# A change to a kernel

A Trainium2 kernel in raw Bass. Each change is traced through the code before it is run; then its result is given, and at the end why.

## The inputs

From the reference program:

~~~python
kernel_name = 'mk_adaln_d2_jaxref_r8_0a8568'
~~~

The reference program's inputs, by name, type and shape:

~~~text
L0_attn_x: float32 [8, 512, 128]
L0_attn_ddlerp_w: float32 [128, 128]
L0_attn_mix_r: float32 [128]
L0_attn_mix_k: float32 [128]
L0_attn_mix_v: float32 [128]
L0_attn_mix_g: float32 [128]
L0_attn_mix_w: float32 [128]
L0_attn_r_w: float32 [128, 128]
L0_attn_k_w: float32 [128, 128]
L0_attn_v_w: float32 [128, 128]
L0_attn_g_w: float32 [128, 128]
L0_attn_w_w: float32 [128, 128]
L0_attn_out_w: float32 [128, 128]
L0_attn_gn_weight: float32 [128]
L0_attn_gn_bias: float32 [128]
L0_ffn_ln_scale: float32 [128]
L0_ffn_ln_bias: float32 [128]
L0_ffn_gate_w: float32 [8, 128]
L0_ffn_Wg: float32 [8, 128, 256]
L0_ffn_Wu: float32 [8, 128, 256]
L0_ffn_Wd: float32 [8, 256, 128]
L0_ffn_sWg: float32 [128, 256]
L0_ffn_sWu: float32 [128, 256]
L0_ffn_sWd: float32 [256, 128]
L0_c: float32 [8, 128]
L0_wmod: float32 [128, 768]
L1_attn_pos_emb: float32 [1024, 128]
L1_attn_global_memory: float32 [1, 64, 128]
L1_attn_conv_w: float32 [128, 128, 4]
L1_attn_conv_b: float32 [128]
L1_attn_gate_w: float32 [256, 128]
L1_attn_gate_b: float32 [128]
L1_attn_out_w: float32 [128, 128]
L1_attn_out_b: float32 [128]
L1_ffn_Wgate: float32 [128, 8]
L1_ffn_bgate: float32 [8]
L1_ffn_W1: float32 [8, 128, 256]
L1_ffn_b1: float32 [8, 256]
L1_ffn_W2: float32 [8, 128, 256]
L1_ffn_b2: float32 [8, 256]
L1_ffn_Wg: float32 [8, 256, 256]
L1_ffn_bg: float32 [8, 256]
L1_ffn_Wl: float32 [8, 256, 256]
L1_ffn_bl: float32 [8, 256]
L1_ffn_W3: float32 [8, 256, 128]
L1_ffn_b3: float32 [8, 128]
L1_c: float32 [8, 128]
L1_wmod: float32 [128, 768]
~~~

## The kernel

This version passes the check below. Parts that the changes do not touch are left out, as marked.

~~~python
from contextlib import ExitStack
import concourse.bass as bass
from concourse import mybir
F32 = mybir.dt.float32
I32 = mybir.dt.int32
U32 = mybir.dt.uint32
ALU = mybir.AluOpType
ACT = mybir.ActivationFunctionType
AX = mybir.AxisListType.X
P = 128
NB, T = 8, 512
NT = T // P
H, DH = 16, 8
E, F = 8, 256
# ... lines 15 to 27 left out
LN_EPS, GN_EPS, ROUTE_EPS = 1e-5, 0.00064, 1e-5
# ... lines 29 to 39 left out
def build(nc, io):
    nc.disable_value_cache = True
    with ExitStack() as ctx:
# ... lines 43 to 46 left out
        psum = ctx.enter_context(nc.psum_tensor("bank", [P, 8, 512], F32))
        bank = [psum[:, i, :] for i in range(8)]
# ... lines 49 to 81 left out
        X = x[:, :, :]
# ... lines 83 to 85 left out
        pays = sb("pay", [P, 2, NT, ROW]), sb("pay1", [P, 2, NT, ROW])
        h2s = tuple(pay[:, 0, :, 0:P] for pay in pays)
# ... lines 88 to 144 left out
        srt, ex = sb("srt", [P, NT, E]), sb("ex", [P, NT, E])
        idx = sb("idx", [P, NT, E], U32)
        idxf = sb("idxf", [P, NT, E])
        rsm = sb("rsm", [P, 6, NT])
        oh = sb("oh", [P, 2, NT, E])
        msum = sb("msum", [P, NT, E])
        base = sb("base", [P, NT + 1, E])
        pos = sb("pos", [P, NT, E])
        slotf = sb("slotf", [P, 2, NT])
        slotss = sb("slot", [P, 2, NT], U32), sb("slot1", [P, 2, NT], U32)
        dcur = sb("dcur", [P, 2, NT])
        tnb = sb("tnb", [1, 3, E])
        tnbi = sb("tnbi", [1, E], I32)
        tcmp = region[0:1, 6:8, :].rearrange("p a n -> p (a n)")[:, 0:MAXB * E].rearrange("p (j e) -> p j e", e=E)
        tf = sb("tf", [1, 4, MAXB])
        tab = sb("tab", [1, 2, MAXB], I32)
        padrow = sb("padrow", [1, E], I32)
        recg = hh[:, 0, :]
        nrm = hh[:, 1, :].rearrange("p (l w t h c) -> p l w t h c", l=2, w=2, t=2, c=DH)
        maxl = wam[:, 5:9, :]
        values_g = sb("values_g", [P, NHG, HG * (QD + DH)])
        ones_g = sb("ones_g", [P, HG * (QD + DH)])
        values_l = region[:, 12:15, :].rearrange("p a n -> p (a n)")[:, 0:NT * H * (2 * DH + 1)].rearrange("p (t h c) -> p t h c", t=NT, h=H // 2)
        mask4, mask32 = sb("mask4", [P, HG]), sb("mask32", [P, QD])
        negmask, anymask = sb("negmask", [P, HG]), sb("anymask", [P, 1])
        pick_g, pick_l = sb("pick_g", [P, HG, P]), sb("pick_l", [P, WIN])
        recl = sb("recl", [P, 2, H])
        names = ("settled prep_q load_w load_w2 load_x stored silu_c mod_mm mod_ev mod_done mod_st load_m prep_v "
                 "ln1_st ln1_rs a_xh1 a_tr a_hT a_d a_dd a_t a_A a_v a_vS a_r a_rS a_k a_kS a_z a_tz a_dec a_g "
                 "a_tg a_gs st_v ld_u0 ld_u1 ld_u2 a_kv a_scan a_pr a_acc a_sq a_gn a_on a_onT a_y1 a_owg a_swg a_y a_proj a_x "
                 "ln2_st ln2_rs a_xh2 a_h2 a_hb a_st3 a_rs3 a_h2p a_h2T a_lg r0 r_sorted r_exp "
                 "b_uv b_su b_a b_y b_acc b_x c_x0 st_x0 st_x1 st_xf load_f load_k load_bias load_a load_b0 load_d f_x pad load_b "
                 "m_tab q_m q_p q_f scattered pay_free copied "
                 "c_xh1 c_tr c_hT c_xT c_conv c_comp c_gaug_t c_gaug c_gm c_xm c_va_t c_va "
                 "load_s c_S c_al c_mx c_max_t c_neg c_E c_exp c_pv0 c_pv1 c_rec c_ng "
                 "c_nl c_ntr c_nev c_gate c_tm c_dl c_mix c_oT c_owg "
                 "c_proj c_x c_xh2 c_h2p c_h2T c_lg r1 r1d r1x r1t r1w "
                 "c_h2").split()
        M_NAMES = "ld00 ld01 ld10 ld11 sc00 sc01 sc10 sc11 tin xT up s z tz zT dn s2 g o to oT out yb y".split()
        names += [f"load_y{b}" for b in range(NB // 2)]
        names += ["m_" + n for n in M_NAMES]
        class Semaphores(dict):
            def __missing__(self, name):
                assert name in names, name
# ... lines 189 to 195 stand in the diff
                return bank[6]
            return bank[4] if b < LAST - 1 else bank[b - LAST + 1]
        def h2_bank(b):
            return bank[5] if b < LAST - 1 else bank[b - LAST + 3]
        def pay_of(layer, b):
            return pays[b % 2]
        def slot_of(layer, b):
            return slotss[b % 2]
        def h2_of(layer, b):
            return h2s[b % 2]
        block = ctx.enter_context(nc.Block())
        def bc(ap, n, axis):
            ap = ap.unsqueeze(axis)
            shape = list(ap.shape)
            shape[axis] = n
            return ap.to_broadcast(shape)
        loads = [(consts[:, :], io["consts"]), (vecs[:, :], io["vecs"]), (cT[:, :, :], io["cT"]),
                 (wmod[:, :, :], io["wmod"]), (wa0[:, :, :], io["wa0"]), (gate0[:, :], io["gate0"]),
                 (gatec[:, 1, :], io["gate1"]), (rbias[:, 1, :], io["bgate"].partition_broadcast(P)),
                 (wsh[:, :], io["wsh"]), (wshd[:, :, :], io["wshd"])]
        loads_later = [(w0uv[:, :, :], io["w0uv"]),
                 (w0d[:, :, :, :], io["w0d"]),
                 (posT[:, :], io["posT"]), (convw[:, :, :], io["convw"]), (gtT[:, G:2 * G], io["gmT"]),
                 (gwT[:, :, :], io["gwT"]), (wo1[:, :], io["wo1"]), (outb[:, :], io["outb"].squeeze(0).partition_broadcast(P)),
                 (w12[:, :, :], io["w12"]), (w1d[:, :, :, :], io["w1d"]),
                 (io["slots"][E * CAP:E * CAP + E * P, :], io["padrows"][E * P:2 * E * P, :])]
        rows_of = lambda ap: ap.rearrange("b (t p) d -> b p t d", p=P)
        xsrc, xres = rows_of(io["x"]), rows_of(io["xres"])
        yres = io["y"][0:YPAD, :].rearrange("(b t p k) d -> b p t k d", b=NB, t=NT, k=2)
        xall = region[:, NB:2 * NB, :].rearrange("p b (t d) -> p b t d", t=NT)
        gball = w0d[:, 4:8, :, :].rearrange("p a c n -> p (a c) n")
        yall = wgl[:, :, :, :].rearrange("p b c (t d) -> p b (c t d)", d=P).rearrange("p b (t k d) -> p b t k d", t=NT, k=2)
        xout = io["out"].rearrange("b (t p) d -> b p t d", p=P)
        SCAT = 2 * NT * 16
        TAB_STEPS, Q_STEPS, MOD_STEPS = 17, 12, 6
        SCALE = float(DH) ** -0.5
        SG, SL = NT * NHG, 2 * NHG
        UNITS = SG + SL
        UNIT_BANK = ((6, 7), (4, 6))
        S_STEPS, E_STEPS, PV_STEPS, REC_STEPS, NEG_STEPS, VA_STEPS = 32, 32, 8, 5, 5, 5
# ... lines 236 to 250 left out
        def ok(b):
            return 0 <= b < NB
# ... lines 253 to 255 left out
        def experts_from(engine, l, g, h, halves):
            n = (g - l * PASSES) * 2 * HB + h * HB
            ap = tab[0:1, 1, n:n + halves * HB] if isinstance(n, int) else tab[0:1, 1, bass.ds(n, halves * HB)]
            ex = nc.values_load_multi_w_load_instructions(ap, engines=[engine], min_val=0, max_val=E - 1,
                                                          skip_runtime_bounds_check_because="the table's second row is the expert's number cut at E - 1")[1]
            return [ex[q * HB:(q + 1) * HB] for q in range(halves)]
# ... lines 262 to 444 left out
                sp.wait_ge(S["c_h2"], (t - 1) * 2 + 2)
                settled(sp)
                sp.dma_start(mrow[:, M_SB:M_CB + 1, :].rearrange("p k d -> p (k d)"),
                             io["mods"][1, t, M_SB * P:(M_CB + 1) * P].partition_broadcast(P)).then_inc(S["load_s"], 16)
                sp.wait_ge(S["c_xh2"], t * 4 + 4)
                settled(sp)
                sp.dma_start(xres_of(t), X).then_inc(S["st_x1"], 16)
                sp.wait_ge(S["st_x1"], t * 16 + 16)
                settled(sp)
            attention_rows(step, tail)
            sp.wait_ge(S["q_f"], 2 * NB * Q_STEPS)
            blocks(1, "load_bias", [(bgl[:, :, :], io["bgl"].partition_broadcast(P)), (b3, io["b3"].partition_broadcast(P)),
                       (gball, io["mods"][1, :, M_GB * P:(M_GB + 1) * P].partition_broadcast(P))]
                      + [(xall[:, b, :, :], xres[b]) for b in range(NB)])
            all_scattered(1)
            for b in range(NB):
                sp.dma_start(yall[:, b, :, :, :], yres[b]).then_inc(S[y_loaded(b)[0]], 16)
            for b in range(NB):
                sp.wait_ge(S["f_x"], b * 3 + 3)
                sp.dma_start(xout[b], xall[:, b, :, :]).then_inc(S["stored"], 16)
            sp.wait_ge(S["stored"], NB * 16)
        Xf = X.rearrange("p t d -> p (t d)")
        @block.vector
        def _(v):
            V = nc.vector
            def ln_stats(src, s, b, stats=stats, mv=mv):
                for t in range(NT):
                    V.bn_stats(stats[:, t, :], src[:, t, :]).then_inc(S[s], 1)
                v.wait_ge(S[s], b * 8 + 4)
                settled(v)
                for t in range(NT):
                    V.bn_aggr(mv[:, t, :], stats[:, t, :]).then_inc(S[s], 1)
                v.wait_ge(S[s], b * 8 + 8)
            def router(layer, b, eps, half):
                s = S[f"r{layer}"]
                n = [0]
                def link(ins, wait=True):
                    n[0] += 1
                    ins.then_inc(s, 1)
# ... lines 484 to 491 stand in the diff
                v.wait_ge(S["a_lg" if layer == 0 else "c_lg"], b + 1)
                if layer == 0:
                    v.wait_ge(S["a_rs3"], 2 * b + 2)
                    link(V.tensor_tensor(lg[:, :, :], ps, bc(rstd3, E, 2), ALU.mult))
                    link(V.tensor_tensor(lg[:, :, :], lg[:, :, :], bc(rbias[:, 0, :], NT, 1), ALU.add))
                else:
                    link(V.tensor_tensor(lg[:, :, :], ps, bc(rbias[:, 1, :], NT, 1), ALU.add))
                settled(v)
                for t in range(NT):
                    link(V.max(srt[:, t, :], lg[:, t, :]), wait=t == NT - 1)
                settled(v)
                for t in range(NT):
                    link(V.max_index(idx[:, t, :], srt[:, t, :], lg[:, t, :]), wait=t == NT - 1)
                V.tensor_tensor(ex[:, :, :], srt[:, :, :], bc(srt[:, :, 0], E, 2), ALU.subtract).then_inc(S["r_sorted"], 1)
                link(V.tensor_copy(idxf[:, :, :], idx[:, :, :]))
# ... lines 507 to 513 stand in the diff
                link(V.scalar_tensor_tensor(out=rsm[:, 1, :], in0=rsm[:, 0, :], scalar=eps, in1=ex[:, :, 1],
                                            op0=ALU.mult, op1=ALU.add))
                link(V.tensor_scalar(rsm[:, 1, :], rsm[:, 1, :], 1.0, None, ALU.add))
                link(V.reciprocal(rsm[:, 2, :], rsm[:, 1, :]))
                link(V.tensor_tensor(rsm[:, 3, :], rsm[:, 2, :], ex[:, :, 1], ALU.mult))
                link(V.tensor_copy(pay_of(layer, b)[:, :, :, P].rearrange("p k t -> p k t"), rsm[:, 2:4, :]))
            def place(layer, b):
                s = S["q_f"]
                n = [0]
                def link(ins):
                    n[0] += 1
                    ins.then_inc(s, 1)
                    v.wait_ge(s, (b + layer * NB) * Q_STEPS + n[0])
                ranks = route_bank(layer, b)[:, 64:64 + NT * E].rearrange("p (t e) -> p t e", e=E)
                totals = route_bank(layer, b)[:, 128:128 + NT * E].rearrange("p (t e) -> p t e", e=E)
                link(V.tensor_copy(pay_of(layer, b)[:, :, :, P + 1].bitcast(U32), dcur[:, :, :]))
                link(V.tensor_scalar(dcur[:, :, :], dcur[:, :, :], 2.0 * T, None, ALU.add))
                v.wait_ge(S["q_p"], b + layer * NB + 1)
                for t in range(NT):
                    link(V.tensor_tensor(base[:, t + 1, :], base[:, t, :], totals[:, t, :], ALU.add))
                link(V.tensor_tensor(pos[:, :, :], ranks, base[:, 0:NT, :], ALU.add))
                link(V.tensor_copy(base[:, 0, :], base[:, NT, :]))
                for k in range(2):
                    link(V.tensor_tensor(oh[:, k, :, :], oh[:, k, :, :], pos[:, :, :], ALU.mult))
                link(V.tensor_reduce(slotf[:, :, :].rearrange("p k t -> p (k t)"), oh[:, :, :, :].rearrange("p k t e -> p (k t) e"),
                                     axis=AX, op=ALU.add))
                assert n[0] + 1 == Q_STEPS
                link(V.tensor_copy(slot_of(layer, b)[:, :, :], slotf[:, :, :]))
            def start_counts():
                V.tensor_copy(base[:, 0, :], consts[:, C_BASE:C_BASE + E]).then_inc(S["prep_q"], 1)
                V.tensor_copy(dcur[:, :, :].rearrange("p k t -> p (k t)"), consts[:, C_DST:C_DST + 2 * NT]).then_inc(S["prep_q"], 1)
            def tables(layer):
                s = S["m_tab"]
                n = [0]
                def link(ins):
                    n[0] += 1
                    ins.then_inc(s, 1)
                    v.wait_ge(s, layer * TAB_STEPS + n[0])
                blk = consts[0:1, C_BLK:C_BLK + MAXB]
                nbf, cum, one = tnb[:, 0, :], tnb[:, 1, :], tnb[:, 2, :]
# ... lines 554 to 556 left out
                link(V.tensor_scalar(tnbi[:, :], nbf, P - 1.0, None, ALU.add))
# ... lines 558 to 560 left out
                link(V.tensor_tensor_scan(out=cum, data0=one, data1=nbf, initial=0.0, op0=ALU.mult, op1=ALU.add))
                link(V.tensor_tensor(tcmp, bc(blk, E, 2), bc(cum, MAXB, 1), ALU.is_ge))
                link(V.tensor_reduce(ej, tcmp, axis=AX, op=ALU.add))
                link(V.tensor_tensor(tcmp, tcmp, bc(nbf, MAXB, 1), ALU.mult))
                link(V.tensor_reduce(sj, tcmp, axis=AX, op=ALU.add))
                link(V.tensor_tensor(sj, blk, sj, ALU.subtract))
                link(V.tensor_scalar(sj, sj, float(P), None, ALU.mult))
                link(V.scalar_tensor_tensor(out=rj, in0=ej, scalar=float(CAP), in1=sj, op0=ALU.mult, op1=ALU.add))
# ... lines 569 to 571 left out
                assert n[0] == TAB_STEPS
            def experts(l):
                def m(x):
                    return S["m_" + x]
                def first(h):
                    for k in range(HB):
                        n = g * 2 * HB + h * HB + k
                        if l == 1:
# ... lines 580 to 582 left out
                            V.tensor_tensor(bS[:, k, :], bank[k][:, :], b12[:, bass.ds(ex_of[h][k], 1), :].squeeze(1), ALU.add).then_inc(m("s"), 1)
# ... lines 584 to 588 left out
                def second(h):
                    v.wait_ge(S["load_bias"], 32)
                    for k in range(HB + 1):
                        n = g * 2 * HB + h * HB + k
                        if k < HB:
                            v.wait_ge(m("dn"), n - L1 + 1)
                            V.tensor_tensor(bS[:, k, :], bank[k][:, :], bgl[:, bass.ds(ex_of[h][k], 1), :].squeeze(1), ALU.add).then_inc(m("s2"), 1)
# ... lines 596 to 598 left out
                def last(h):
                    for k in range(HB):
                        n = g * 2 * HB + h * HB + k
                        v.wait_ge(m("out"), g * 2 * HB + (h + 1) * HB)
                        V.tensor_tensor(bYb[:, k, :], bank[7][:, k * P:(k + 1) * P], b3[:, bass.ds(ex_of[h][k], 1), :].squeeze(1), ALU.add).then_inc(m("yb"), 1)
# ... lines 604 to 630 left out
            def add_experts(b, sem_, X, gate, yin=yin):
                y = yin[:, :, 0, :]
                V.tensor_tensor(y, y, yin[:, :, 1, :], ALU.add).then_inc(S[sem_], 1)
# ... lines 634 to 636 left out
                V.tensor_tensor(X, X, y, ALU.add).then_inc(S[sem_], 1)
# ... lines 638 to 658 left out
            V.tensor_scalar(modT[:, :, 1:4:2, :], mT[:, :, 1:4:2, :], 1.0, None, ALU.add).then_inc(S["mod_ev"], 1)
# ... lines 660 to 663 left out
            V.tensor_scalar(mods[:, :, M_CB, :], mods[:, :, M_CB, :], 1.0, None, ALU.add).then_inc(S["mod_done"], 1)
# ... lines 665 to 670 left out
            for k in (M_GA, M_GB):
                V.scalar_tensor_tensor(out=mods[:, :, k, :], in0=msg[:, :, k, :], scalar=-1.0, in1=mab[:, :, k, :], op0=ALU.add,
# ... lines 673 to 682 left out
            def lerp(b):
# ... lines 684 to 687 left out
                V.scalar_tensor_tensor(out=eT, in0=tT, scalar=1.0, in1=dT, op0=ALU.add,
                                       op1=ALU.mult).then_inc(S["a_A"], 1)
                v.wait_ge(S["a_A"], 2 * b + 1)
                V.scalar_tensor_tensor(out=aT_, in0=eT, scalar=0.5, in1=hs, op0=ALU.mult,
                                       op1=ALU.add).then_inc(S["a_A"], 1)
            def gate(b):
# ... lines 694 to 696 left out
                V.scalar_tensor_tensor(out=gss[b % 2], in0=tg, scalar=1.0, in1=bank[3][:, :], op0=ALU.add,
                                       op1=ALU.mult).then_inc(S["a_gs"], 1)
            def unit(b, j):
# ... lines 700 to 708 left out
                V.tensor_tensor_scan(out=vrow[:, j, :], data0=decs[b % 2], data1=bank[1], initial=0.0,
                                     op0=ALU.mult, op1=ALU.add).then_inc(S["a_scan"], 1)
            def head_variance(b):
                n = [0]
                def link(ins):
                    n[0] += 1
                    ins.then_inc(S["a_gn"], 1)
                    if n[0] < 4:
                        v.wait_ge(S["a_gn"], b * 16 + n[0])
                gv, gy = gnr[:, 0, :], gnr[:, 1, :]
                v.wait_ge(S["a_sq"], 2 * b + 2)
                link(V.tensor_reduce(gv, sq.rearrange("p (a c) -> p a c", c=DH), axis=AX, op=ALU.add))
                link(V.tensor_scalar(gv, gv, 1.0 / DH, GN_EPS, ALU.mult, ALU.add))
                link(V.tensor_scalar(gy.bitcast(I32), gv.bitcast(I32), 1, None, ALU.logical_shift_right))
                link(V.tensor_scalar(gy.bitcast(I32), gy.bitcast(I32), -1.0, float(RSQRT_MAGIC), ALU.mult, ALU.add))
            def head_norm(b):
                v.wait_ge(S["a_gn"], b * 16 + 16)
                if b:
                    v.wait_ge(S["a_onT"], b)
                V.tensor_tensor(on.rearrange("p t (h c) -> p (t h) c", c=DH),
                                accS.rearrange("p (a c) -> p a c", c=DH), bc(gnr[:, 1, :], DH, 2), ALU.mult).then_inc(S["a_on"], 1)
            def stats_second(b):
                v.wait_ge(S["a_x"], b + 1)
                if b:
                    v.wait_ge(S["ln2_rs"], 4 * b)
                ln_stats(Xs[b % 2], "ln2_st", b)
            def stats_third(b):
                v.wait_ge(S["a_h2"], b + 1)
                if b:
                    v.wait_ge(S["a_rs3"], 2 * b)
                ln_stats(h2_of(0, b), "a_st3", b, stats3, mv3)
            def shared_product(b, c):
                v.wait_ge(S["b_uv"], b * 2 * FC + 2 * c + 2)
                if b:
                    v.wait_ge(S["b_y"], b)
                V.tensor_tensor(a_sb[:, c, :], s_sb[:, c, :], bank[0][:, :], ALU.mult).then_inc(S["b_a"], 1)
            def step(i):
                n, m, a, b, c = i + 3, i + 2, i + 1, i - 1, i - 2
                if ok(i):
                    unit(i, 0)
                if ok(c):
                    router(0, c, ROUTE_EPS, 0)
                if ok(i):
                    unit(i, 1)
                if ok(b):
                    head_norm(b)
                if ok(c):
                    shared_product(c, 0)
                if ok(i):
                    unit(i, 2)
                    unit(i, 3)
                    unit(i, 4)
                    unit(i, 5)
                if ok(c):
                    router(0, c, ROUTE_EPS, 1)
                if ok(a):
                    gate(a)
                if ok(m):
                    shift(m)
                if ok(b):
                    stats_second(b)
                if ok(i):
                    unit(i, 6)
                    unit(i, 7)
                if ok(c):
                    place(0, c)
                    shared_product(c, 1)
                if ok(n):
                    stats_first(n)
                if ok(m):
                    lerp(m)
                if ok(b):
                    stats_third(b)
                if ok(i):
                    head_variance(i)
            recurrent_rows(step)
            tables(0)
            start_counts()
            v.wait_ge(S["prep_q"], 4)
            experts(0)
            def add_front(b):
                v.wait_ge(S["load_f"], 48 * b + 48)
                add_experts(b, "c_x0", xf, mgb)
            def stats_front(b):
                ln_stats(xf, "ln1_st", b + NB, statsf, mvf)
            def positions(b, p):
                v.wait_ge(S["c_hT"], b + 1)
                V.tensor_tensor(xTs[p], xTs[p], posT[:, :], ALU.add).then_inc(S["c_xT"], 1)
            def global_keys(b, p):
                v.wait_ge(S["c_comp"], b + 1)
                V.tensor_tensor(gmk[p], bc(gtT[:, :], HG, 1), bc(mask4[:, :], 2 * G, 2), ALU.mult).then_inc(S["c_gm"], 1)
            def max_global(b, t):
                v.wait_ge(S["c_S"], scores_before(b, t + 1))
                for g in range(NHG):
                    V.tensor_reduce(maxg[:, t, g * QD:g * QD + HG], bank[g].rearrange("p (h k) -> p h k", h=HG),
                                    axis=AX, op=ALU.max).then_inc(S["c_mx"], 1)
            def max_local(b, l):
                v.wait_ge(S["c_S"], local_scores_before(b, l + 1))
                for g in range(NHG):
                    V.tensor_reduce(maxl[:, 2 * l:2 * l + 2, g * QD:g * QD + HG], bank[g].rearrange("p (t h k) -> p t h k", t=2, h=HG),
                                    axis=AX, op=ALU.max).then_inc(S["c_mx"], 1)
            def norm_global(b, p):
                for r in (HG - 2, HG - 1):
                    v.wait_ge(S[f"c_pv{r % 2}"], pv_count(b, r))
                V.reciprocal(recg, bank[7]).then_inc(S["c_rec"], 1)
                v.wait_ge(S["c_rec"], b * REC_STEPS + 1)
                V.tensor_tensor(lgT[p][:, 0, :], bank[6], recg, ALU.mult).then_inc(S["c_ng"], 1)
            def norm_local(b, l, t):
# ... lines 817 to 821 left out
                V.reciprocal(rec, pv[:, :, :, 2 * DH]).then_inc(S["c_rec"], 1)
# ... lines 823 to 827 left out
            def mix(b, p):
                v.wait_ge(S["c_tm"], b + 1)
                v.wait_ge(S["c_dl"], b + 1)
                V.scalar_tensor_tensor(out=eT, in0=tT, scalar=1.0, in1=dT, op0=ALU.add,
                                       op1=ALU.mult).then_inc(S["c_mix"], 1)
                v.wait_ge(S["c_mix"], b + 1)
                V.scalar_tensor_tensor(out=oT, in0=eT, scalar=0.5, in1=lgT[p][:, 0, :], op0=ALU.mult,
                                       op1=ALU.add).then_inc(S["c_oT"], 1)
            def residual(b):
                v.wait_ge(S["c_owg"], 3 * b + 3)
                v.wait_ge(S["c_proj"], b + 1)
                V.tensor_tensor(Xf, Xf, bank[4], ALU.add).then_inc(S["c_x"], 1)
                v.wait_ge(S["c_x"], b + 1)
                ln_stats(X, "ln2_st", b + NB)
            def modulate(b):
# ... lines 843 to 848 left out
                V.tensor_tensor(h2, h2, bc(mrow[:, M_SB, :], NT, 1), ALU.add).then_inc(S["c_h2"], 1)
            def step(i):
# ... lines 851 to 857 left out
                if ok(d):
                    router(1, d, 0.0, 0)
                if ok(i):
                    max_local(i, 1)
                if ok(d):
                    router(1, d, 0.0, 1)
# ... lines 864 to 890 left out
            def tail(t):
                norm_local(t, 1, 1)
                modulate(t - 1)
                router(1, t - 2, 0.0, 0)
                router(1, t - 2, 0.0, 1)
# ... lines 896 to 898 left out
                router(1, t - 1, 0.0, 0)
                router(1, t - 1, 0.0, 1)
                place(1, t - 1)
                modulate(t)
                router(1, t, 0.0, 0)
                router(1, t, 0.0, 1)
# ... lines 905 to 907 left out
            V.tensor_reduce(mask4[:, :], headmask.rearrange("p (g r) -> p r g", r=HG), axis=AX, op=ALU.max).then_inc(S["prep_v"], 1)
            V.tensor_reduce(mask32[:, :], ident.rearrange("p (g x) -> p x g", x=QD), axis=AX, op=ALU.max).then_inc(S["prep_v"], 1)
# ... lines 910 to 916 left out
            V.tensor_reduce(anymask[:, :], mask32[:, 0:HG], axis=AX, op=ALU.max).then_inc(S["prep_v"], 1)
# ... lines 918 to 928 left out
        def _(p):
            G_ = nc.gpsimd
            def ln_scale(s_stats, s_rs, b, veps=veps, mv=mv, rstd=rstd, earlier=0):
                p.wait_ge(S[s_stats], 8 * (b + earlier) + 8)
                settled(p)
                G_.tensor_scalar(veps[:, :], mv[:, :, 1], LN_EPS, None, ALU.add).then_inc(S[s_rs], 1)
# ... lines 935 to 937 left out
            def ln_scale_less(s_stats, s_n, b, veps, mv, rstd, nb):
# ... lines 939 to 942 left out
                G_.tensor_scalar(veps[:, :], mv[:, :, 1], LN_EPS, None, ALU.add).then_inc(S[s_n], 1)
# ... lines 944 to 955 left out
            def scatter(l, b, k):
# ... lines 957 to 962 left out
                for t in range(NT):
                    p.indirect_dma_start(io["slots"], bass.IndirectOffsetOnAxis(ap=slot_of(l, b)[:, k, t:t + 1], axis=0),
                                         pay_of(l, b)[:, k, t, :], None).then_inc(S["scattered"], 16)
# ... lines 966 to 968 left out
            def results(l):
                def body(g, i, par, last):
                    for h in range(2):
                        for k in range(HB):
                            p.wait_ge(S["m_y"], g * 2 * HB + h * HB + k + 2)
                            settled(p)
                            p.indirect_dma_start(io["y"], bass.IndirectOffsetOnAxis(ap=xins[par][:, h, k, P + 1:P + 2].bitcast(U32), axis=0),
# ... lines 976 to 983 left out
            def decay(a):
                p.wait_ge(S["a_tz"], a + 1)
                settled(p)
                G_.tensor_scalar(decs[a % 2], decs[a % 2], 1.0, DECAY, ALU.add, ALU.mult).then_inc(S["a_dec"], 1)
# ... lines 988 to 1002 left out
            def head_rsqrt(b):
                n = [4]
                def link(ins):
                    n[0] += 1
                    ins.then_inc(S["a_gn"], 1)
                    p.wait_ge(S["a_gn"], b * 16 + n[0])
                gv, gy, ga_ = gnr[:, 0, :], gnr[:, 1, :], gnr[:, 2, :]
                p.wait_ge(S["a_gn"], b * 16 + 4)
                for _ in range(3):
                    link(G_.tensor_tensor(ga_, gy, gy, ALU.mult))
                    link(G_.tensor_tensor(ga_, ga_, gv, ALU.mult))
                    link(G_.tensor_scalar(ga_, ga_, -0.5, 1.5, ALU.mult, ALU.add))
# ... lines 1015 to 1069 left out
            def gated_out(b):
# ... lines 1071 to 1074 left out
                G_.tensor_tensor(X, X, bc(obg[:, :], NT, 1), ALU.add).then_inc(S["c_owg"], 1)
# ... lines 1076 to 1112 left out
        def _(a):
            A = nc.scalar
            a.wait_ge(S["load_w"], 16 * len(loads))
            for l in range(2):
                A.activation(siluc[:, l, :], cT[:, l, :], ACT.Silu).then_inc(S["silu_c"], 1)
# ... lines 1118 to 1123 left out
            def second_copy(l, b):
                a.wait_ge(S["c_h2"], 2 * b + 2)
                A.activation(pay_of(l, b)[:, 1, :, 0:P], h2_of(l, b), ACT.Copy).then_inc(S["copied"], 1)
            def normalise(src, dst, rstd, nb, s):
                for t in range(NT):
                    ins = A.activation(dst[:, t, :], src[:, t, :], ACT.Identity, scale=rstd[:, t:t + 1], bias=nb[:, t:t + 1])
# ... lines 1130 to 1140 left out
            def modulate_first(b):
# ... lines 1142 to 1145 left out
                A.activation(hT[:, 1:T + 1], bank[2][:, :], ACT.Identity, scale=col(0, 1, b), bias=col(0, 0, b)).then_inc(S["a_hT"], 1)
            def decide(b):
                a.wait_ge(S["a_dd"], b + 1)
                A.activation(tT, bank[3][:, :], ACT.Tanh).then_inc(S["a_t"], 1)
                a.wait_ge(S["a_t"], 2 * b + 1)
                A.activation(tT, tT, ACT.Tanh, scale=0.5).then_inc(S["a_t"], 1)
            def value(b):
                a.wait_ge(S["a_v"], b + 1)
                if b:
                    a.wait_ge(S["st_v"], 32 * b)
                A.activation(vS, bank[2][:, :], ACT.Copy).then_inc(S["a_vS"], 1)
            def reception(b):
                a.wait_ge(S["a_r"], b + 1)
                A.activation(rS, bank[3][:, :], ACT.Copy).then_inc(S["a_rS"], 1)
            def key(b):
                a.wait_ge(S["a_k"], b + 1)
                if b >= 2:
                    a.wait_ge(S["a_scan"], (b - 1) * DH)
                A.activation(kSs[b % 2], bank[2][:, :], ACT.Copy).then_inc(S["a_kS"], 1)
            def key_bank(b):
                a.wait_ge(S["a_kS"], 2 * b + 1)
                if b:
                    a.wait_ge(S["a_scan"], b * DH)
                A.activation(bank[4], kSs[b % 2], ACT.Copy).then_inc(S["a_kS"], 1)
            def decay(b):
                a.wait_ge(S["a_z"], b + 1)
                if b >= 2:
                    a.wait_ge(S["a_scan"], (b - 1) * DH)
                A.activation(decs[b % 2], bank[2][:, :], ACT.Tanh, scale=0.5).then_inc(S["a_tz"], 1)
            def gate_tanh(b):
                a.wait_ge(S["a_g"], b + 1)
                if b:
                    a.wait_ge(S["a_gs"], b)
                A.activation(tg, bank[3][:, :], ACT.Tanh, scale=0.5).then_inc(S["a_tg"], 1)
            def squares(b):
                a.wait_ge(S["a_acc"], (b + 1) * DH)
                if b:
                    a.wait_ge(S["a_on"], b)
                A.activation(sq, bank[7][:, :], ACT.Square).then_inc(S["a_sq"], 1)
                A.activation(accS, bank[7][:, :], ACT.Copy).then_inc(S["a_sq"], 1)
            def silu(c, k):
                a.wait_ge(S["b_uv"], c * 2 * FC + 2 * k + 1)
# ... lines 1188 to 1194 stand in the diff
                    a.wait_ge(S["a_proj"], b)
                A.activation(y1, bank[5][:, :], ACT.Identity, scale=gnv[:, 0:1], bias=gnv[:, 1:2]).then_inc(S["a_y1"], 1)
            def attended(b):
                a.wait_ge(S["a_proj"], b + 1)
                A.activation(Xs[b % 2].rearrange("p t d -> p (t d)"), bank[5][:, :], ACT.Copy).then_inc(S["a_x"], 1)
            def shared(c):
                a.wait_ge(S["b_y"], c + 1)
                A.activation(Xs[c % 2].rearrange("p t d -> p (t d)"), bank[0][:, :], ACT.Copy).then_inc(S["b_x"], 1)
            def modulate_second(b):
                a.wait_ge(S["a_h2p"], b + 1)
                if b:
                    a.wait_ge(S["b_uv"], b * 2 * FC)
                    a.wait_ge(S["a_lg"], b)
                A.activation(h2T, bank[5][:, :], ACT.Identity, scale=col(0, 3, b), bias=col(0, 2, b)).then_inc(S["a_h2T"], 1)
            def routed_rows(b):
                a.wait_ge(S["a_hb"], b + 1)
                a.wait_ge(S["pay_free"], max(1, b))
                src = bank[5].rearrange("p (t d) -> p t d", t=NT)
                A.activation(h2_of(0, b), src, ACT.Copy).then_inc(S["a_h2"], 1)
            def routed_again(b):
                src = bank[5].rearrange("p (t d) -> p t d", t=NT)
                A.activation(pay_of(0, b)[:, 1, :, 0:P], src, ACT.Copy).then_inc(S["copied"], 1)
            def step(i):
                n, m, a, b, c = i + 3, i + 2, i + 1, i - 1, i - 2
                if ok(a):
                    value(a)
                if ok(c):
                    silu(c, 0)
                if ok(a):
                    reception(a)
                if ok(b):
                    scale_heads(b)
                if ok(a):
                    key(a)
                    decay(a)
                    gate_tanh(a)
                if ok(c):
                    router_exp(c)
                if ok(m):
                    modulate_first(m)
# ... lines 1235 to 1255 left out
            def experts(l):
# ... lines 1257 to 1260 left out
                def inputs_T(h):
                    a.wait_ge(m("tin"), 2 * g + h + 1)
                    A.activation(bxT[:, h % 2, :], bank[4][:, :], ACT.Copy).then_inc(m("xT"), 1)
                def turned(h, k, s_in, s_out):
                    a.wait_ge(m(s_in), num(h, k) + 1 - (L1 if s_in == "to" else 0))
                    A.activation(bT[:, k, :], bank[5 + k % 2][:, 0:2 * P], ACT.Copy).then_inc(m(s_out), 1)
                def gate(h, k):
                    if l == 0:
                        a.wait_ge(m("up"), num(h, k) + 1)
                        A.activation(bG[:, k, :], bank[k][:, 0:F], ACT.Silu).then_inc(m("g"), 1)
                    else:
                        a.wait_ge(m("s2"), num(h, k) - L1 + 1)
                        A.activation(bG[:, k, :], bS[:, k, 0:F], ACT.Silu).then_inc(m("g"), 1)
                def weigh(h, k):
# ... lines 1275 to 1279 left out
                    A.activation(bY[:, h, k, :], src, ACT.Copy, scale=xin[:, h, k, P:P + 1]).then_inc(m("y"), 1)
# ... lines 1281 to 1346 left out
            def modulate_front(b, p):
                a.wait_ge(S["c_tr"], b + 1)
                A.activation(xTs[p], bank[5], ACT.Identity, scale=col(1, 1, b), bias=col(1, 0, b)).then_inc(S["c_hT"], 1)
            def compressed(b):
                a.wait_ge(S["c_conv"], b + 1)
                A.activation(gtT[:, 0:G], bank[4][:, 0:G], ACT.Identity, bias=vec(V_CONVB)).then_inc(S["c_comp"], 1)
            def local_values(b):
                a.wait_ge(S["c_va_t"], 2 * b + 2)
                for w in range(2):
                    keys = slice(w * WIN, (w + 1) * WIN)
                    for k in range(2):
                        o = w * (2 * DH + 1) + k * DH
                        A.activation(values_l[keys, :, :, o:o + DH],
                                     bank[4][keys, :].rearrange("p (t k h c) -> p k t h c", t=NT, k=2, c=DH)[:, k, :, :, :], ACT.Copy).then_inc(S["c_va"], 1)
            def global_values(b):
                a.wait_ge(S["c_va_t"], 2 * b + 1)
                A.activation(values_g[:, :, :].rearrange("p g (r x) -> p g r x", x=QD + DH)[:, :, :, 0:DH],
                             bank[5][:, 0:P].rearrange("p (g r c) -> p g r c", g=NHG, c=DH), ACT.Copy).then_inc(S["c_va"], 1)
            def less_max_global(b):
                a.wait_ge(S["c_max_t"], 2 * b + 1)
                A.activation(negmax, bank[7], ACT.Copy, scale=-1.0).then_inc(S["c_neg"], 1)
            def less_max_local(b):
                a.wait_ge(S["c_max_t"], 2 * b + 2)
                for r in range(HG):
                    A.activation(negmax_l[:, r, :], bank[5], ACT.Copy, scale=negmask[:, r:r + 1]).then_inc(S["c_neg"], 1)
            def exps(b, k):
# ... lines 1373 to 1377 left out
                for g in range(NHG):
                    if k < HG:
                        A.activation(expT[k % 2][:, g, :], bank[g], ACT.Exp, scale=SCALE).then_inc(S["c_exp"], 1)
                    else:
                        A.activation(expT_l[k % 2][:, :, g % 2 * HG:(g % 2 + 1) * HG, g // 2, :],
                                     bank[g].rearrange("p (t r q) -> p t r q", t=2, r=HG), ACT.Exp, scale=SCALE).then_inc(S["c_exp"], 1)
            def mixed_T(b, p, l):
                a.wait_ge(S["c_ntr"], b * 2 + l + 1)
                src = bank[5][0:WIN, :].rearrange("p (w t k q) -> p k w t q", w=2, t=2, k=2)
                for k in range(2):
                    dst = lgT[p][k * WIN:(k + 1) * WIN, 1, :].rearrange("p (l t w q) -> p l w t q", l=2, t=2, w=2)
                    A.activation(dst[:, l, :, :, :], src[:, k, :, :, :], ACT.Copy).then_inc(S["c_nev"], 1)
            def gate_tanh(b):
                a.wait_ge(S["c_gate"], b + 1)
                A.activation(tT, bank[5], ACT.Tanh, scale=0.5, bias=gnv[:, 2:3]).then_inc(S["c_tm"], 1)
            def h2_T(b):
                a.wait_ge(S["c_h2p"], b + 1)
                A.activation(h2T1, h2_bank(b), ACT.Copy).then_inc(S["c_h2T"], 1)
            def second_exp(b):
                a.wait_ge(S["r_sorted"], b + NB + 1)
                A.activation(ex[:, :, :], ex[:, :, :], ACT.Exp).then_inc(S["r_exp"], 1)
# ... lines 1399 to 1449 left out
        def _(t_):
# ... lines 1451 to 1461 left out
            def logits(layer, b, h2T=h2T):
                for t in range(NT):
                    ins = M(route_bank(layer, b)[:, t * E:(t + 1) * E], h2T[:, tile(t)], gatec[:, layer, :], start=True, stop=True)
                return ins
            def rank(l, b):
                t_.wait_ge(S["q_m"], b + l * NB + 1)
                ms = msum[:, :, :].rearrange("p t e -> p (t e)")
                M(route_bank(l, b)[:, 64:64 + NT * E], consts[:, C_TRI:C_TRI + P], ms, start=True, stop=True)
                M(route_bank(l, b)[:, 128:128 + NT * E], consts[:, C_ONE:C_ONE + P], ms, start=True, stop=True).then_inc(S["q_p"], 1)
# ... lines 1471 to 1532 left out
                t_.wait_ge(S["b_a"], (c + 1) * FC)
                t_.wait_ge(S["a_swg"], c + 1)
                M(bank[0][:, :], ident, Xs[c % 2].rearrange("p t d -> p (t d)"), start=True, stop=False, skip_group_check=True)
                for k in range(NT):
                    for f in range(FC):
                        ins = M(bank[0][:, tile(k)], a_sb[:, f, tile(k)], swg[:, f, :], start=False,
                                stop=k == NT - 1 and f == FC - 1, skip_group_check=True)
                ins.then_inc(S["b_y"], 1)
            def heads_T(b):
                t_.wait_ge(S["a_on"], b + 1)
                if b:
                    t_.wait_ge(S["copied"], b)
                transposes(bank[5], on).then_inc(S["a_onT"], 1)
            def attended(b):
                t_.wait_ge(S["a_y1"], b + 1)
                t_.wait_ge(S["load_b0"], 32 * b + 32)
                M(bank[5][:, :], ident, Xs[b % 2].rearrange("p t d -> p (t d)"), start=True, stop=False, skip_group_check=True)
                t_.wait_ge(S["a_owg"], b + 1)
                t_.wait_ge(S["a_y"], b + 1)
                for t in range(NT):
                    ins = M(bank[5][:, tile(t)], y1[:, tile(t)], owg[:, :], start=False, stop=t == NT - 1, skip_group_check=True)
                ins.then_inc(S["a_proj"], 1)
            def second_T(b):
                t_.wait_ge(S["a_xh2"], b + 1)
                transposes(bank[5], xh).then_inc(S["a_h2p"], 1)
            def back(b):
                t_.wait_ge(S["a_h2T"], b + 1)
                for t in range(NT):
                    ins = nc.tensor.transpose(bank[5][:, tile(t)], h2T[:, tile(t)], ident)
                ins.then_inc(S["a_hb"], 1)
            def first_logits(b):
                t_.wait_ge(S["a_h2T"], b + 1)
                if b:
                    t_.wait_ge(S["q_f"], (b - 1) * Q_STEPS + NT + 3)
                logits(0, b).then_inc(S["a_lg"], 1)
            def step(i):
                m, a, b, c = i + 2, i + 1, i - 1, i - 2
                if ok(a):
                    reception(a)
                    key(a)
                    gate(a)
                if ok(c):
                    up(c, 0)
                    rank(0, c)
                if ok(b):
                    heads_T(b)
                if ok(i):
                    accumulate(i, 0)
                if ok(a):
                    decay(a)
                if ok(m):
                    first_T(m)
                if ok(b):
                    attended(b)
                if ok(c):
                    up_gate(c, 1)
                if ok(i):
                    accumulate(i, 1)
                    accumulate(i, 2)
                    accumulate(i, 3)
                    accumulate(i, 4)
                if ok(c):
                    up(c, 1)
                if ok(m):
                    decide(m)
                if ok(i):
                    accumulate(i, 5)
                if ok(b):
                    second_T(b)
                if ok(i):
                    accumulate(i, 6)
                if ok(b):
                    back(b)
                if ok(i):
                    accumulate(i, 7)
                if ok(c):
                    down(c)
                if ok(b):
                    first_logits(b)
                    up_gate(b, 0)
                if ok(m):
                    value(m)
            recurrent_rows(step)
            def experts(l):
                def m(x):
                    return S["m_" + x]
                def num(h, k):
                    return g * 2 * HB + h * HB + k
                def inputs_T(h):
                    q = par ^ (h // 2)
                    x_ = xins[q]
                    t_.wait_ge(m(f"ld{q}{h % 2}"), (uses(l, i + (h // 2) * par, q) + 1) * 16 * HB)
                    for k in range(HB):
                        ins = nc.tensor.transpose(bank[4][:, tile(k)], x_[:, h % 2, k, 0:P], ident)
                    ins.then_inc(m("tin"), 1)
                def up(h, k):
                    if k == 0:
                        t_.wait_ge(m("xT"), 2 * g + h + 1)
                    w = (w0uv if l == 0 else w12)[:, bass.ds(ex_of[h][k], 1), :].squeeze(1)
# ... lines 1632 to 1896 left out
            def step(i):
# ... lines 1898 to 1920 left out
                if ok(d):
                    rank(1, d)
# ... lines 1923 to 1962 left out
            def tail(t):
# ... lines 1964 to 1969 left out
                rank(1, t - 2)
                out(t)
                route(t - 1)
                rank(1, t - 1)
                h2_T(t)
                route(t)
                rank(1, t)
# ... lines 1977 to 1979 left out
def kernel(**inputs):
# ... lines 1981 to 1989 left out
    ins["consts"] = C(np.concatenate([eye, eye - group / DH, np.full((P, P), 1.0 / P, np.float32),
# ... lines 1991 to 1996 left out
                                      np.tile(np.arange(MAXB, dtype=np.float32), (P, 1))], axis=1).astype(np.float32))
# ... lines 1998 to 2000 left out
    ins["vecs"] = C(np.stack(cols, axis=1))
    ins["cT"] = C(np.stack([v["L0_c"].T, v["L1_c"].T], axis=1))
    ins["wmod"] = C(np.stack([v["L0_wmod"], v["L1_wmod"]], axis=1))
    ins["wa0"] = C(np.stack([v["L0_attn_" + n].T for n in ("ddlerp_w", "r_w", "k_w", "v_w", "g_w", "w_w", "out_w")], axis=1))
# ... lines 2005 to 2010 left out
    ins["wsh"] = C(np.concatenate([v["L0_ffn_sWg"], v["L0_ffn_sWu"]], axis=1))
    ins["wshd"] = C(v["L0_ffn_sWd"].reshape(FC, P, P).transpose(1, 0, 2))
    ins["w0uv"] = C(np.concatenate([v["L0_ffn_Wg"], v["L0_ffn_Wu"]], axis=2).transpose(1, 0, 2))
    ins["w0d"] = C(v["L0_ffn_Wd"].reshape(E, FC, P, P).transpose(2, 0, 1, 3))
    ins["w12"] = C(np.concatenate([v["L1_ffn_W1"], v["L1_ffn_W2"]], axis=2).transpose(1, 0, 2))
    ins["wgl"] = C(np.concatenate([v["L1_ffn_Wg"], v["L1_ffn_Wl"]], axis=2).reshape(E, FC, P, 2 * F).transpose(2, 0, 1, 3))
    ins["w1d"] = C(v["L1_ffn_W3"].reshape(E, FC, P, P).transpose(2, 0, 1, 3))
    ins["b12"] = C(np.concatenate([v["L1_ffn_b1"], v["L1_ffn_b2"]], axis=1))
    ins["bgl"] = C(np.concatenate([v["L1_ffn_bg"], v["L1_ffn_bl"]], axis=1))
# ... lines 2020 to 2036 left out
~~~

## The check

Each version is built for the chip and then run in the instruction-level simulator with its race detector on. The run must end, and the outputs must be finite and agree with the reference within bounds. A version can fail by a data race, a semaphore race, a deadlock, NaN or inf, wrong values, a read of memory that it has not written, or a refusal by the build. The simulator fills memory that was never written with NaN and refuses most reads of bytes that still belong to an earlier tile.

## Change 1, to the kernel above

~~~diff
--- before.py
+++ after.py
@@ -189,7 +189,9 @@
                 self[name] = sem(name)
                 return self[name]
         S = Semaphores()
-        R_STEPS = (19, 18)
+        R_STEPS = (18, 18)
+        ex_p = bank[6][:, 192:192 + NT * E].rearrange("p (t e) -> p t e", e=E)
+        den_p = bank[6][:, 256:256 + NT]
         LAST = NB - 1
         def route_bank(layer, b):
             if layer == 0:
@@ -484,8 +486,8 @@
                     if wait:
                         v.wait_ge(s, b * R_STEPS[layer] + n[0])
                 if half == 1:
-                    n[0] = R_STEPS[layer] - 6
-                    weights(layer, b, eps, link)
+                    n[0] = R_STEPS[layer] - (5 if layer == 0 else 6)
+                    (weights_first if layer == 0 else weights)(layer, b, eps, link)
                     assert n[0] == R_STEPS[layer], n[0]
                     return
                 ps = route_bank(layer, b)[:, 0:NT * E].rearrange("p (t e) -> p t e", e=E)
@@ -507,7 +509,15 @@
                 for k in range(2):
                     link(V.tensor_tensor(oh[:, k, :, :], bc(iota, NT, 1), bc(idxf[:, :, k], E, 2), ALU.is_equal))
                 V.tensor_tensor(msum[:, :, :], oh[:, 0, :, :], oh[:, 1, :, :], ALU.add).then_inc(S["q_m"], 1)
-                assert n[0] == R_STEPS[layer] - 6, n[0]
+                assert n[0] == R_STEPS[layer] - (5 if layer == 0 else 6), n[0]
+            def weights_first(layer, b, eps, link):
+                pay = pay_of(layer, b)
+                v.wait_ge(S["r_exp"], b + 1)
+                link(V.tensor_reduce(rsm[:, 0, :], ex_p, axis=AX, op=ALU.add))
+                link(V.scalar_tensor_tensor(out=den_p, in0=rsm[:, 0, :], scalar=eps, in1=ex_p[:, :, 1], op0=ALU.mult, op1=ALU.add))
+                link(V.tensor_scalar(rsm[:, 1, :], den_p, 1.0, None, ALU.add))
+                link(V.reciprocal(pay[:, 0, :, P], rsm[:, 1, :]))
+                link(V.tensor_tensor(pay[:, 1, :, P], pay[:, 0, :, P], ex_p[:, :, 1], ALU.mult))
             def weights(layer, b, eps, link):
                 v.wait_ge(S["r_exp"], b + layer * NB + 1)
                 link(V.tensor_reduce(rsm[:, 0, :], ex[:, :, :], axis=AX, op=ALU.add))
@@ -1188,7 +1198,7 @@
                 A.activation(s_sb[:, k, :], bank[0][:, :], ACT.Silu).then_inc(S["b_su"], 1)
             def router_exp(c):
                 a.wait_ge(S["r_sorted"], c + 1)
-                A.activation(ex[:, :, :], ex[:, :, :], ACT.Exp).then_inc(S["r_exp"], 1)
+                A.activation(ex_p, ex[:, :, :], ACT.Exp).then_inc(S["r_exp"], 1)
             def scale_heads(b):
                 a.wait_ge(S["a_onT"], b + 1)
                 if b:
~~~

### Trace

**Step 1. The hunks.**
- Hunk 1: `R_STEPS` goes from (19, 18) to (18, 18). Two views of PSUM bank 6 are added. `ex_p` is columns 192..223 (4 x 8) and `den_p` is columns 256..259.
- Hunk 2: half 1 of layer 0 sets the count to 18 - 5 = 13 and calls `weights_first`. Layer 1 keeps 18 - 6 = 12 and `weights`.
- Hunk 3: the assertion of half 0 changes to match. `weights_first` is new: five VectorE links on `rsm`, `ex_p`, `den_p` and columns P of the pay buffer, with a wait on `r_exp`.
- Hunk 4: ScalarE's `router_exp(c)` reads `ex` in SBUF and writes `ex_p` in bank 6.

**Step 2. Step counts.** Layer 0, half 0 has 2 logits links, 4 `max`, 4 `max_index`, 1 `idxf` copy and 2 `is_equal`: 13, which is 18 - 5. Half 1 adds reduce, scalar_tensor_tensor, tensor_scalar, reciprocal and tensor_tensor: 18. Layer 1 has 1 + 4 + 4 + 1 + 2 = 12, plus 6 = 18. For b = 1 the first wait value is 18 + 1 = 19, following a total of 18 increments. The numbers agree. Any user of `r0` in the lines left out cannot be seen.

**Step 3. Bounds and operand rules.** Bank 6 holds 512 fp32 columns. Logits take 0..31, ranks 64..95, totals 128..159, `ex_p` 192..223 and `den_p` 256..259, so no bytes overlap. ScalarE and VectorE may both write PSUM in fp32. VectorE may take at most one tensor input from PSUM. `in0=rsm` with `in1=ex_p` is one; `pay[:, 0, :, P]` with `ex_p` is one; the reduce and the tensor_scalar each have one. All are legal. No matmul of layer 0 accumulates onto the new columns, so the written-bits do not matter to them.

**Step 4. Data inside the chain.** `ex_p` is written by `router_exp` before `r_exp` rises, and VectorE waits `r_exp >= b + 1`. Each link waits for its own completion, so `den_p`, `rsm[:, 1]` and `pay[:, 0, :, P]` have landed before their readers. Is the `ex` buffer reused too early? The subtraction for c + 1 comes after half 1 of c, which waited for ScalarE's read. The pay columns hold the same values as before: 1/den in k = 0, and its product with the second exponential in k = 1. They were formerly written at the end of the same half. `stats_third(b)` waits `a_h2`, which follows `pay_free` in `routed_rows`, in an earlier step than the router of that block.

**Step 5. Who else touches bank 6?** `route_bank(0, b)` is bank 6. TensorE writes logits and both rank products there; VectorE reads the logits in half 0 and ranks and totals in `place`. ScalarE now writes there. The Trainium skill's page on PSUM says that two different engines on one bank and quadrant collide even at disjoint columns, so every cross-engine pair needs an order.

**Step 6. Against logits.** Exp of c waits `r_sorted`, which follows VectorE's logits reads, which follow `a_lg` = c + 1. The next logits, for c + 1, wait `q_f >= c * 12 + 7`. In `place(0, c)`, links 1 to 7 are two copies or adds, four `base` adds and `pos`, the last bank-6 read. `place` follows half 1 on VectorE, whose last link has been waited for, and half 1 followed `r_exp`. This pair is closed for both ScalarE and VectorE. Notably the wait covers rank reads at other columns than the logits.

**Step 7. Against rank, early and middle trips.** `rank(0, c)` waits `q_m >= c + 1`; `router_exp(c)` waits `r_sorted >= c + 1`. VectorE raises `r_sorted` before `q_m`, and neither wait mentions the other engine. Is there an indirect order? In step i, TensorE issues `up(c, 0)`, `rank(0, c)`, then `heads_T(b)`, which raises `a_onT`. ScalarE runs `scale_heads(b)` with `a.wait_ge(S["a_onT"], b + 1)` before `router_exp(c)`. Matmuls complete in program order, so `a_onT` = b + 1 implies that rank finished.
- i = 2: c = 0, b = 1. ScalarE waits `a_onT >= 2`, raised after rank 0. Closed.
- i = 5: c = 3, b = 4. The wait is for 5, after rank 3. Closed.
- i = 8: c = 6, b = 7. The wait is for 8, after rank 6. Closed.

**Step 8. The last trip.** i = 9: c = 7, b = 8, a = 10, m = 11. Only c passes `ok`. ScalarE's printed list shrinks to `silu(7, 0)` then `router_exp(7)`. `silu(7, 0)` waits `b_uv >= 7*2*FC + 1`, met by `up_gate(7, 0)` of step 8, which precedes rank 7. `router_exp(7)` waits only `r_sorted >= 8`. TensorE does `up(7, 0)` and `rank(0, 7)`, which waits `q_m >= 8`. Between `r_sorted` and `q_m` VectorE has the idxf copy, two compares and the sum, none waiting on ScalarE. No printed wait orders ScalarE's write of bank 6 columns 192..223 against TensorE's writes of columns 64..159.

**Step 9. VectorE in that trip.** After half 0, VectorE runs `shared_product(7, 0)`, which waits `b_uv >= 7*2*FC + 2`, raised by `up(7, 0)`, issued before rank. Half 1 then waits `r_exp >= 8`, itself unordered with rank 7. The reduce reading `ex_p` and the write of `den_p` are therefore also unordered with the two rank matmuls; `q_p` is waited for only in `place`. Formerly these used SBUF, so nothing was needed.

**Step 10. Later use of bank 6.** `turned` in the experts uses bank 5 or 6. Its TensorE producer lies in lines left out and depends on rows scattered after routing, so no second fault is asserted there.

**Step 11. Weighing.** Values, counts and operand rules hold. The fault expected first is a bank conflict at block 7: `router_exp` on ScalarE against `rank(0, 7)` on TensorE, followed by the VectorE reads. On an actual schedule the exponential may end before rank begins, but no wait guarantees it, and a detector working from ordering should report it. The remaining doubt is whether disjoint columns of a bank are reported when the times do not meet. The forecast is a data race.

Verdict before the run: it fails with a data race (chance of passing: 23 in 100).

### Result

The version failed with a data race.

~~~text
PsumBankConflict: PSUM bank conflict (core 0): PE WRITE(bank) and the earlier Activation WRITE(bank) both use PSUM bank 6, partitions 0-31, and nothing orders them: the earlier instruction is Activation instruction #224 and engine PE is only synchronized with Activation instructions through #223.
Prior Instruction I-9879 : ACT Activation wait:S[r_sorted]>=8 out=[dt.float32@bank_set+3264:[[4096, 128], [1, 32]]] in=[dt.float32@ex_set:[[32, 128], [1, 32]], 0, 1, 0] func=ActivationFunctionType.Exp  update:S[r_exp]++1
Current Instruction I-12581 :  PE Matmult wait:S[q_m]>=8 out=[dt.float32@bank_set+3136:[[4096, 128], [1, 32]]] in=[dt.float32@msum_set:[[32, 128], [1, 32]], dt.float32@consts_set+512:[[752, 128], [1, 128]]] start_tensor_calc=True stop_tensor_calc=True tile_size=(128, 128) tile_position=(0, 0) 
~~~

## Trying a fix

Step 8 found it: Activation #224, I-9879 with `r_sorted >= 8`, is `router_exp(7)`; PE's I-12581 with `q_m >= 8` is `rank(0, 7)`. Both use bank 6, and PE is synchronized only through #223. A wait for `q_p` before the exponential also orders step 9's VectorE accesses.

~~~diff
--- before.py
+++ after.py
@@ -1199,4 +1199,5 @@
             def router_exp(c):
                 a.wait_ge(S["r_sorted"], c + 1)
+                a.wait_ge(S["q_p"], c + 1)
                 A.activation(ex_p, ex[:, :, :], ACT.Exp).then_inc(S["r_exp"], 1)
             def scale_heads(b):
~~~

The second rank matmul raises `q_p` once per block, so `c + 1` counts both, and VectorE's `r_exp` wait carries the order on to `weights_first`. No deadlock is expected: `rank(0, c)` needs `q_m` from half 0, and trips with a valid `b` already reach `router_exp` only after rank, through `a_onT`. The remaining risk is a left-out user of bank 6 or of `r0` that the first fault hid. Chance of passing: 88 in 100.

The patched version passed the check.

The pass confirms that ScalarE's write now follows both rank products, and VectorE's accesses in `weights_first` follow through `r_exp`; the patched version was not run on a chip. The patch cures the fault and keeps the whole change. It gives up only the freedom of the exponential to overlap or precede rank at block 7, since `a_onT` already ordered the earlier ones. Layer 1 needs no such mend: `second_exp` stays in SBUF.

## Why change 1 failed

The deciding rule, from the Trainium skill's PSUM page and borne out by the message, is that accesses of two engines to one bank and quadrant must be ordered even when their columns are disjoint.

Before the change the exponential read and wrote `ex` in SBUF, so these lines needed no order against rank. By the same page, overlap on a chip raises a collision error and a colliding ScalarE write is mostly dropped, so a chip is exposed too. Overlap in time was not run.

The trace in hindsight. Step 8 decided it, after step 7 showed `a_onT` ordering blocks 0 to 6. The message settles the doubt of step 11: disjoint columns are reported.

Step 8 took the run to i = 9 from left-out lines of `recurrent_rows`; the message confirms block 7. Step 9 took the `b_uv` increments from the unprinted body of `up`. Its second fault, VectorE on `ex_p` and `den_p` against rank, was not reported because the run stopped first. The patched version does not have it: ScalarE waits for `q_p` before it raises `r_exp`, and VectorE waits for `r_exp`. Step 10 left the experts' use of bank 6 open; the patched version's run raised nothing there.

To carry over. When a result moves from SBUF into a PSUM bank that other engines use, pair the new access with every other engine's access to that bank in the same 32-partition quadrants, whatever the columns. Redo the pairing for the last trip of a pipelined loop, where an `if ok(b)` can drop the wait that ordered all earlier trips.
